# A change to a kernel

A Trainium2 kernel in raw Bass. Each change is traced through the code before it is run; then its result is given, and at the end why.

## The inputs

The reference program's inputs, by name, type and shape:

~~~text
x: float32 [16, 64, 64, 96]
L0_conv_W1: float32 [384, 96]
L0_conv_b1: float32 [384]
L0_conv_W2: float32 [96, 384]
L0_conv_b2: float32 [96]
L0_conv_coef: float32 [384, 3]
L1_conv_W_in: float32 [384, 96]
L1_conv_conv_w: float32 [192, 3]
L1_conv_conv_b: float32 [192]
L1_conv_W_x: float32 [38, 192]
L1_conv_W_dt: float32 [192, 6]
L1_conv_b_dt: float32 [192]
L1_conv_A_log: float32 [192, 16]
L1_conv_D: float32 [192]
L1_conv_W_out: float32 [96, 192]
~~~

## The kernel

This version passes the check below. Parts that the changes do not touch are left out, as marked.

~~~python
from contextlib import ExitStack
import numpy as np
import concourse.bass as bass
from concourse import mybir
F32 = mybir.dt.float32
BF16 = mybir.dt.bfloat16
ALU = mybir.AluOpType
ACT = mybir.ActivationFunctionType
NS, HH, WW, C = 16, 64, 64, 96
L = HH * WW
GROUP = 3
HID = 384
NF = HID // 128
GW, GH = 100, 98
NB = GW // 4
BC = 4 * GH
DI, DSTATE, RANK = 192, 16, 6
T = 512
NC8 = L // T
NJ, NQ = DI // 32, DSTATE // 4
NU = NJ * NQ
NG = NU // 3
NHC, NAV, NHS = 6, 8, 6
XB_H = 8
LEAD = 2
RING = 3
BATCH = 8
AT = {
    "pe": dict(pb=1, red=5),
    "act": dict(xn=8, mid=23, batch=BATCH + 6),
    "dve": dict(y0=15, y1=3),
    "pool": dict(u=23, bc=(16, 21), gate=4),
    "sp": dict(rd=(1, 2, 3, 5), ru=(6, 8, 10, 12), cs=(15, 16, 17, 18), dl=20, du=4, x1=21, out=14),
}
LAG = {"pe": 0, "act": 6, "dve": 3, "pool": 2, "sp": 1}
UNRINGED = ("SLD", "WLD", "DLD")
BATCHED = ("X", "Z", "DBC", "DT")
def s_steps():
    out = []
    for b in range(HH // XB_H):
        out += [("ST", b), ("SA", b), ("SB", b)]
    return out
def w_steps():
    out = []
    for b in range(NB + 3):
        if b < NB:
            out.append(("W_up", b))
        if 1 <= b <= NB:
            out += [("W_f", b - 1, f) for f in range(NF)]
        if b >= 3 and (b % 2 == 0 or b == NB + 2):
            out.append(("W_dn", (b - 3) // 2))
        if 2 <= b <= NB + 1:
            out.append(("W_2", b - 2))
    return out
def d_steps():
    return [(h, k) for k in range(NC8) for h in ("D_lo", "D_hi")]
W_HEAD = 62
OFFSET = {"S": 2, "D": 1}
def even(steps, lo, hi):
    free = [p for p in range(lo, hi + 1) if not BATCH <= p % NU < BATCH + 2]
    return [(free[i * len(free) // len(steps)], st) for i, st in enumerate(steps)]
def mamba_rows(k, z_only=False):
    at = k * NU + BATCH
    x = [] if z_only else [("X", k, 0), ("X", k, 1)]
    rows = [(at, st) for st in x + [("Z", k, 0)]] + [(at + 1, ("Z", k, 1))]
    return rows + ([] if z_only else [(at + 5, ("DBC", k)), (at + 9, ("DT", k, 0)), (at + 9, ("DT", k, 1))])
def stage_rows(s, w_head, w_tail, d):
    rows, w = [], w_steps()
    if s:
        rows += [(0, ("SLD", 0))] + even(s_steps(), 3, 84) + [(90, ("SG1", 0)), (95, ("SG2", 0))]
    if w_head:
        rows += [(91, ("WLD", 0)), (100, ("WG", 0))] + even(w[:2], 100, 103) + even(w[2:W_HEAD], 105, NC8 * NU - 1)
    if w_tail:
        rows += even(w[W_HEAD:], 0, 86)
    if d:
        rows += [(88, ("DLD", 0)), (94, ("DG", 0))] + even(d_steps(), 96, 133) + [(138, ("DG1", 0)), (143, ("DG2", 0))]
    return rows
def padded(rows):
    rows = sorted(rows, key=lambda r: r[0])
    n = sum(st[0] not in UNRINGED for _, st in rows)
    return rows + [(rows[-1][0], ("PAD", i)) for i in range(-n % RING)]
def plan_of(kind):
    rows = stage_rows(kind in ("first", "full"), kind in ("first", "full"), kind in ("first", "full", "tail"),
                      kind in ("first", "full", "tail"))
    for k in range(NC8):
        if kind != "last" or k < NC8 - LEAD:
            rows += mamba_rows(k)
        elif k == NC8 - LEAD:
            rows += mamba_rows(k, True)
        rows.append((k * NU + 7, ("PAD", -1) if kind == "first" and k == 0 else ("OUT", k)))
    if kind == "last":
        rows.append((NC8 * NU + 7, ("OUT", NC8)))
    return padded(rows)
def plan_before():
    rows = [r for r in stage_rows(False, True, False, False) if r[0] > 140]
    for k in (NC8 - 2, NC8 - 1):
        rows += [r for r in mamba_rows(k) if not (k == NC8 - 2 and r[1][0] == "Z")]
    return padded(rows)
def head_before():
    return [st for p, st in stage_rows(True, True, False, False) if 90 <= p <= 140]
def alone(*streams):
    rows = []
    for steps in streams:
        rows += [(i / len(steps), st) for i, st in enumerate(steps)]
    return padded(rows)
def build(nc, A):
    ctx = ExitStack()
    with ctx:
        def sb(name, shape, dt=F32):
            return ctx.enter_context(nc.sbuf_tensor(name, shape, dt))
        def ps(name, shape):
            return ctx.enter_context(nc.psum_tensor(name, shape, F32))
        def sem(name):
            return ctx.enter_context(nc.semaphore(name))
        t1_d = nc.dram_tensor("t1_scratch", [NS, GW, HH * C], F32, kind="Internal").ap()
        v2_d = nc.dram_tensor("v2_scratch", [NS, HH, GW, C], F32, kind="Internal").ap()
        xt_d = nc.dram_tensor("xt_scratch", [NS, C, L], F32, kind="Internal").ap()
        x1_d = nc.dram_tensor("x1_scratch", [NS, C, L], F32, kind="Internal").ap()
        dl_d = nc.dram_tensor("delta_scratch", [2, DI, T], F32, kind="Internal").ap()
        du_d = nc.dram_tensor("deltax_scratch", [2, DI, T], F32, kind="Internal").ap()
        dc_d = nc.dram_tensor("c_scratch", [2, DSTATE, T], F32, kind="Internal").ap()
# ... lines 122 to 141 left out
        wo = sb("wo", [C, 2, C])
        nega = sb("nega", [128, NQ, NJ])
        dskip = sb("dskip", [C, 2])
        selb = sb("selb", [C, NQ, 128], BF16)
        rsel = sb("rsel", [128, 32])
        xb = sb("xb", [128, 2, 4, C])
# ... lines 148 to 173 left out
        x1o = sb("x1o", [C, T])
        xn = sb("xn", [C, 2, T + 2])
        xcs = sb("xcs", [C, 4, 2, T])
        zs = sb("zs", [C, 2, 2, T])
        dlt = sb("dlt", [C, 2, T])
        dbc = sb("dbc", [128, T])
        bc3 = sb("bc3", [C, 4, T], BF16)
        rep_d = sb("rep_d", [128, 2, NJ, T])
        rep_u = sb("rep_u", [128, 2, NJ, T])
        cs = sb("cs", [128, 2, NQ, T])
        av = sb("av", [128, NAV, T])
        hs = sb("hs", [128, NHS, T])
        hc = sb("hc", [128, NHC, T])
        w2t = hc[:, 0, 0:NF * C].rearrange("p (f c) -> p f c", f=NF)
        cwb = hs[0:C, 0:2, :].rearrange("p a b -> p (a b)")[:, 0:2 * C * 3]
        winx = hs[0:C, 2, 0:DI]
        sels = hs[0:C, 5, :]
        coef = hs[:, 3, 0:3 * NF].rearrange("p (f k) -> p f k", f=NF)
        fcst = hs[:, 4, 0:NF]
        state = sb("state", [128, NG, 3])
        zero_state = sb("zero_state", [128, 1])
        os_ = sb("os_", [128, 4, C])
        cb = ps("cb", [128, RING, 512])
        b3 = ps("b3", [128, 3, 512])
        pb = ps("pb", [128, 512])
        py = ps("py", [128, 512])
        ld_w = sem("ld_w")
        sp_passed = sem("sp_passed")
        zset = sem("zset")
        setup_v = sem("setup_v")
        setup_a = sem("setup_a")
        pe_conv = sem("pe_conv")
        cb_free = [sem(f"cb_free{i}") for i in range(RING)]
        xb_ld = [sem("xb_ld0"), sem("xb_ld1")]
        t1_st = sem("t1_st")
        t1_ld = [sem("t1_ld0"), sem("t1_ld1")]
        v2_st = [sem("v2_st0"), sem("v2_st1")]
        rr_ld = [sem("rr_ld0"), sem("rr_ld1")]
        xs_bn = sem("xs_bn")
        xt_st = sem("xt_st")
        xt_ld = [sem("xt_ld0"), sem("xt_ld1")]
# ... lines 215 to 224 left out
        act_xn = sem("act_xn")
        pool_u = sem("pool_u")
        pool_bc = sem("pool_bc")
        act_mid = sem("act_mid")
        act_hi = sem("act_hi")
        dl_st = sem("dl_st")
        du_st = sem("du_st")
        dc_st = sem("dc_st")
        rd_ld = [sem("rd_ld0"), sem("rd_ld1")]
        ru_ld = [sem("ru_ld0"), sem("ru_ld1")]
        cs_ld = [sem("cs_ld0"), sem("cs_ld1")]
        pe_b = sem("pe_b")
        act_a = sem("act_a")
        dve_bu = sem("dve_bu")
        dve_h = sem("dve_h")
        pool_st = sem("pool_st")
        pool_hc = sem("pool_hc")
        pe_red = sem("pe_red")
        dve_y = sem("dve_y")
        pool_y = sem("pool_y")
        out_st = sem("out_st")
        xtok = A["x"].rearrange("s h w c -> s (h w) c")
        otok = A["out"].rearrange("s h w c -> s (h w) c")
        def tok(ap, s, t0_, n):
            v = ap[bass.ds(s, 1), t0_:t0_ + n, :].rearrange("o t c -> (o t) c")
            return v.rearrange("(i p) c -> p i c", p=128)
        loads = [
            (up_w[:, :, :], A["up_w"]), (up_h[:, :], A["up_h"]), (dn_h[:, :], A["dn_h"]),
            (dn_w[:, :], A["dn_w"]), (ident[:, :], A["ident"]), (gavg[:, :], A["gavg"]),
            (w1t[:, :], A["W1T"]), (w2t[:, :, :], A["W2T"].rearrange("(f p) c -> p f c", p=128)),
            (g2[:, 0, :, 0:C], A["W1"].rearrange("(f p) c -> p f c", p=128)),
            (b1t[:, :], A["b1"]),
            (coef[:, :, :], A["coef"].rearrange("(f p) k -> p f k", p=128)),
            (b2t[:, :], A["b2"].rearrange("(c o) -> c o", o=1)),
            (winx, A["WinT"][:, 0:DI]), (winz[:, :], A["WinT"][:, DI:2 * DI]),
            (wo[:, :, :], A["WoT"].rearrange("(t p) e -> p t e", p=C)),
            (nega[:, :, :], A["A_lay"]),
            (dskip[:, :], A["D"]),
            (sels, A["sel"][:, 0:NQ * 128]),
            (rsel[:, :], A["rsel"]),
            (cwb, A["conv_w"].rearrange("p t k -> (p t k)").partition_broadcast(C)), (tapb[:, :], A["conv_b"]),
# ... lines 266 to 271 left out
        N_FREE = len(loads) - 2
        HEAD = w_steps()[:W_HEAD] + [("WLD", 0), ("WG", 0)]
        SETUP_STEPS = 3
        N_SETUP = 12
        BEFORE = [alone([("SLD", 0)] + s_steps() + [("SG1", 0), ("SG2", 0)]),
                  alone([("WLD", 0), ("WG", 0)] + w_steps(), [("SLD", 0)] + s_steps()),
                  alone([("DLD", 0), ("DG", 0)] + d_steps() + [("DG1", 0), ("DG2", 0)], head_before()), plan_before()]
        FIRST, FULL, TAIL, LAST = [plan_of(kind) for kind in ("first", "full", "tail", "last")]
        LOOPS = NS - 2
        def ringed(plan):
            return sum(st[0] not in UNRINGED for _, st in plan)
        UF = ringed(FULL)
        starts = [SETUP_STEPS]
# ... lines 285 to 287 left out
        base_tail = base_full + LOOPS * UF
        assert ringed(FIRST) == UF and UF % RING == 0 and all(v % RING == 0 for v in starts)
        class Steps:
            def __init__(self, plan, base, thirds, s, prev=None, whole_w=False):
                self.plan, self.base, self.thirds, self.s, self.prev = plan, base, thirds, s, prev
                self.whole_w = whole_w
                self.at = {st: i for i, st in enumerate(st for _, st in plan if st[0] not in UNRINGED)}
            def find(self, st, user):
                if st in self.at and (st not in HEAD or user in HEAD or self.whole_w):
                    return self.at[st]
                before = {p: i for i, p in enumerate(p for _, p in self.prev if p[0] not in UNRINGED)}
                return before[st] - len(before)
            def sample(self, st):
                if st[0][0] == "W":
                    return self.s + (2 if st in HEAD and not self.whole_w else 1)
                return self.s + OFFSET[st[0][0]]
            def done(self, i):
                return count(pe_conv, self.base + i + 1)
            def freed(self, i):
                return count(cb_free[i % RING], self.thirds + (i // RING + 1))
            def freed_all(self, steps):
                last = [max([i for i in steps if i % RING == p], default=None) for p in range(RING)]
                return [(cb_free[p], self.freed(i)) for p, i in enumerate(last) if i is not None]
        def run(when, unit_fn, step_fn, a_fn, c_fn):
            def iteration(st, chunks, units, last=False):
                todo = list(st.plan)
                for k in chunks:
                    for n in range(NU):
                        if units and k < NC8:
                            unit_fn(st.s, k, n)
                        c_fn(st, k, n)
                        if not (last and k + LEAD >= NC8):
                            a_fn(st, k, n)
                        while todo and when(todo[0]) <= k * NU + n:
                            step_fn(st, todo.pop(0)[1])
                for _, step in todo:
                    step_fn(st, step)
            for plan, base, s, whole_w in zip(BEFORE[:3], starts, (-2, -1, -1), (False, True, False)):
                st = Steps(plan, base, base // RING, s, None, whole_w)
                for _, step in plan:
                    step_fn(st, step)
            iteration(Steps(BEFORE[3], starts[3], starts[3] // RING, -1, BEFORE[2]), (NC8 - 2, NC8 - 1), False)
            iteration(Steps(FIRST, base_full, base_full // RING, 0, BEFORE[3]), range(NC8), True)
            for s in range(1, LOOPS):
                base = base_full + s * UF
                iteration(Steps(FULL, base, base // RING, s, FULL), range(NC8), True)
            iteration(Steps(TAIL, base_tail, base_tail // RING, NS - 2, FULL), range(NC8), True)
            base = base_tail + ringed(TAIL)
            iteration(Steps(LAST, base, base // RING, NS - 1, TAIL), range(NC8 + 1), True, last=True)
        def count(sm, v):
            return max(v, 0)
        def ahead(s, k):
            return (s, k + LEAD) if k + LEAD < NC8 else (s + 1, k + LEAD - NC8)
        block = ctx.enter_context(nc.Block())
        @block.sync
        def _(sp):
# ... lines 344 to 349 left out
            def load_xb(x, b):
                sp.dma_start(xb[:, b % 2], tok(xtok, x, b * T, T)).then_inc(xb_ld[b % 2], 16)
            def load_t1(w, m):
                src = t1_d[bass.ds(w, 1)].rearrange("o w f -> (o w f)").rearrange(
                    "(i p c) -> p i c", p=128, c=C)[:, 5 * m:5 * m + 5, :]
                sp.dma_start(t1r[:, m % 2], src).then_inc(t1_ld[m % 2], 16)
            def load_rr(d, m):
                src = v2_d[bass.ds(d, 1), 4 * m:4 * m + 4].rearrange("o h w c -> (o h) w c").rearrange(
                    "h w c -> w h c")
                sp.dma_start(rr[:, m % 2], src).then_inc(rr_ld[m % 2], 16)
            def load_xt(d, k):
                src = xt_d[bass.ds(d, 1), :, k * T:(k + 1) * T].rearrange("o c t -> (o c) t")
                sp.dma_start(xt[:, k % 2], src).then_inc(xt_ld[k % 2], 16)
            def step(st, key):
                name, b = key[:2]
                if name in BATCHED or name in ("OUT", "PAD"):
# ... lines 366 to 429 left out
            def load_x1c(s, k):
                for p in range(2):
                    sp.wait_ge(x1_st[p], count(x1_st[p], (s + 1) * 64))
                    sp.sem_inc(sp_passed, 1)
                sp.wait_ge(act_xn, count(act_xn, (s * NC8 + k) * 2))
                sp.sem_inc(sp_passed, 1)
                src = x1_d[bass.ds(s, 1), :, k * T:(k + 1) * T].rearrange("o c t -> (o c) t")
                sp.dma_start(x1c[:, :], src).then_inc(x1c_ld, 16)
            def load_x1o(s, k):
                src = x1_d[bass.ds(s, 1), :, k * T:(k + 1) * T].rearrange("o c t -> (o c) t")
                sp.dma_start(x1o[:, :], src).then_inc(x1o_ld, 16)
            def a_part(st, k, n):
                s2, k2 = ahead(st.s, k)
                G2 = s2 * NC8 + k2
# ... lines 444 to 457 left out
            def c_part(st, k, n):
                G = st.s * NC8 + k
                at = AT["sp"]
                if not ((G < -1 or G + 1 >= NS * NC8)):
                    p = (k + 1) % 2
                    if n == at["du"]:
                        sp.wait_ge(pool_u, count(pool_u, G + 2))
                        sp.sem_inc(sp_passed, 1)
                        sp.dma_start(du_d[p].rearrange("(t p) f -> p t f", p=C), dlt[:, :, :]).then_inc(du_st, 16)
                    if n == at["rd"][0]:
                        sp.wait_ge(dl_st, count(dl_st, (G + 2) * 16))
                        sp.sem_inc(sp_passed, 1)
                        sp.wait_ge(act_a, count(act_a, G * NU))
                        sp.sem_inc(sp_passed, 1)
                    if n == at["ru"][0]:
                        sp.wait_ge(du_st, count(du_st, (G + 2) * 16))
                        sp.sem_inc(sp_passed, 1)
                        sp.wait_ge(dve_bu, count(dve_bu, G * NG))
                        sp.sem_inc(sp_passed, 1)
                    if n == at["cs"][0]:
                        sp.wait_ge(dc_st, count(dc_st, (G + 2) * 16))
                        sp.sem_inc(sp_passed, 1)
                        sp.wait_ge(pool_hc, count(pool_hc, G * NU))
                        sp.sem_inc(sp_passed, 1)
                    for r in range(4):
                        rows = slice(32 * r, 32 * r + 32)
                        if n == at["rd"][r]:
                            sp.dma_start(rep_d[rows, p], dl_d[p].rearrange("(j p) f -> p j f", p=32))\
                                .then_inc(rd_ld[p], 16)
                        if n == at["ru"][r]:
                            sp.dma_start(rep_u[rows, p], du_d[p].rearrange("(j p) f -> p j f", p=32))\
                                .then_inc(ru_ld[p], 16)
                        if n == at["cs"][r]:
                            src = dc_d[p].rearrange("(q r) f -> r q f", r=4)[r].partition_broadcast(32)
                            sp.dma_start(cs[rows, p], src).then_inc(cs_ld[p], 16)
                if n == at["out"] and not (G < 1):
                    i = st.at[("OUT", k)]
                    sp.wait_ge(cb_free[i % RING], st.freed(i))
                    sp.sem_inc(sp_passed, 1)
                    k1, s1 = (k - 1) % NC8, st.s + (k - 1) // NC8
                    sp.dma_start(tok(otok, s1, k1 * T, T), os_[:, :, :]).then_inc(out_st, 16)
                if n == at["out"] and k < NC8 and not (G < 0):
                    load_x1o(st.s, k)
            run(lambda row: row[0] + LAG["sp"], lambda s, k, n: None, step, a_part, c_part)
            sp.wait_ge(out_st, count(out_st, NS * NC8 * 16))
            sp.sem_inc(sp_passed, 1)
            sp.wait_ge(xt_st, count(xt_st, NS * 128))
            sp.sem_inc(sp_passed, 1)
            for p in range(2):
                for ld in (rd_ld, ru_ld, cs_ld):
                    sp.wait_ge(ld[p], count(ld[p], NS * NC8 // 2 * 64))
                    sp.sem_inc(sp_passed, 1)
        @block.tensor
        def _(pe):
# ... lines 512 to 521 left out
            pe.wait_ge(setup_a, count(setup_a, 2))
            def step(st, key):
                if key[0] in UNRINGED:
                    return
# ... lines 526 to 552 left out
                elif name in ("SG1", "DG1"):
                    v = int(name == "DG1")
                    pe.wait_ge(dve_d if v else dve_s, count(dve_d if v else dve_s, x * (5 if v else 4) + 1 + v))
                    mm = pe.matmul(bank[0:C, 0:1], gavg[:, :], mv[:, v, 0:1], start=True, stop=True)
                elif name in ("SG2", "DG2"):
                    v = int(name == "DG2")
                    pe.wait_ge(dve_d if v else dve_s, count(dve_d if v else dve_s, x * (5 if v else 4) + 3 + v))
                    mm = pe.matmul(bank[0:C, 0:1], gavg[:, :], vv[:, v:v + 1], start=True, stop=True)
                elif name == "WG":
# ... lines 562 to 565 left out
                elif name == "W_up":
                    for e in range(2):
                        i2 = 2 * b + e
                        m = i2 // 5
                        if i2 % 5 == 0 or e == 0:
                            pe.wait_ge(t1_ld[m % 2], count(t1_ld[m % 2], x * 80 + (m // 2 + 1) * 16))
                        mm = pe.matmul(bank[0:C, e * 2 * GH:(e + 1) * 2 * GH], t1r[:, m % 2, i2 % 5, :],
# ... lines 573 to 591 left out
                elif name in ("D_lo", "D_hi"):
                    hf = int(name == "D_hi")
                    m = 2 * b + hf
                    if hf == 0:
                        pe.wait_ge(xt_ld[b % 2], count(xt_ld[b % 2], x * 64 + (b // 2 + 1) * 16))
                    pe.wait_ge(rr_ld[m % 2], count(rr_ld[m % 2], x * 128 + (m // 2 + 1) * 16))
                    o = bank[0:C, 0:4 * 96].rearrange("c (h w) -> c h w", h=4)
                    pe.matmul(o[:, :, 0:WW], wtot[:, :],
                              xt[:, b % 2, hf * 256:hf * 256 + 256].rearrange("c (h w) -> c h w", h=4),
                              start=True, stop=False, skip_group_check=True)
                    for j in range(4):
# ... lines 603 to 605 left out
            def batched(st, key, bank):
                name, k = key[:2]
                s2, k2 = ahead(st.s, k)
                G2 = s2 * NC8 + k2
                if name == "X":
                    t = key[2]
                    pe.wait_ge(act_xn, count(act_xn, G2 * 2 + 2))
                    for tap in range(3):
                        mm = pe.matmul(bank[0:C, :], wtap[:, tap, t, :], xn[:, k2 % 2, tap:tap + T],
                                       start=(tap == 0), stop=(tap == 2))
                    return mm
                if name == "Z":
                    t = key[2]
                    return pe.matmul(bank[0:C, :], winz[:, C * t:C * t + C], xn[:, (k + 1) % 2, 2:T + 2],
                                     start=True, stop=True)
                if name == "DBC":
                    for t in range(2):
                        mm = pe.matmul(bank[:, :], wx[:, t, :], xcs[:, k2 % 4, t, :], start=(t == 0), stop=(t == 1))
                    return mm
                t = key[2]
                rows = slice(32 + 64 * t, 32 + 64 * t + RANK)
                return pe.matmul(bank[0:C, :], wdt[rows, C * t:C * t + C], dbc[rows, :], start=True, stop=True)
            def out(st, k, bank):
                G = st.s * NC8 + k
                p = (k - 1) % 4
                pe.wait_ge(pool_y, count(pool_y, G))
                pe.wait_ge(x1o_ld, count(x1o_ld, G * 16))
                for b in range(4):
                    tb = slice(128 * b, 128 * b + 128)
                    o = bank[:, C * b:C * b + C]
                    for t in range(2):
                        pe.matmul(o, xcs[:, p, t, tb], wo[:, t, :], start=(t == 0), stop=False)
                    mm = pe.matmul(o, x1o[:, tb], ident[0:C, 0:C], start=False, stop=True)
                return mm
            def spread_b(G, k, g):
                if g == 0:
                    pe.wait_ge(pool_bc, count(pool_bc, G * 2 + 2))
                pe.wait_ge(dve_bu, count(dve_bu, G * NG + g))
                pe.matmul(pb[:, :], selb[:, g % NQ, :], bc3[:, k % 4, :], start=True, stop=True).then_inc(pe_b, 1)
            def reduce(s, k, g):
                G = s * NC8 + k
                hf, q = g // NQ, g % NQ
                pe.wait_ge(pool_hc, count(pool_hc, G * NU + 3 * g + 3))
                if q == 0:
                    pe.wait_ge(dve_y, count(dve_y, G * 2 + hf))
                for j in range(3):
                    mm = pe.matmul(py[32 * j:32 * j + 32, :], rsel[:, :], hc[:, (3 * g + j) % NHC, :],
                                   start=(q == 0), stop=(q == NQ - 1), skip_group_check=True)
                mm.then_inc(pe_red, 1)
            def unit(s, k, n):
                G = s * NC8 + k
                if G == 0 and n == 0:
                    spread_b(G, k, 0)
                if n % 3 == AT["pe"]["pb"]:
                    if n // 3 + 1 < NG:
                        spread_b(G, k, n // 3 + 1)
                    elif not (G + 1 == NS * NC8):
                        spread_b(G + 1, k + 1, 0)
                if n % 3 == AT["pe"]["red"] % 3 and n >= AT["pe"]["red"]:
                    reduce(s, k, (n - AT["pe"]["red"]) // 3)
            def c_part(st, k, n):
                G = st.s * NC8 + k
                late = n + NU - AT["pe"]["red"]
                if late < NU and late % 3 == 0 and not (G < 1):
                    reduce(st.s + (k - 1) // NC8, (k - 1) % NC8, late // 3)
            run(lambda row: row[0], unit, step, lambda st, k, n: None, c_part)
        @block.scalar
        def _(act):
            act.wait_ge(ld_w, count(ld_w, 16 * len(loads)))
            act.activation(nega[:, :, :], nega[:, :, :], ACT.Exp).then_inc(setup_a, 1)
            act.activation(selb[:, :, :].rearrange("p q m -> p (q m)"), sels, ACT.Copy).then_inc(setup_a, 1)
            act.wait_ge(setup_v, count(setup_v, N_SETUP))
            def step(st, key):
                if key[0] in UNRINGED or key[0] in ("PAD", "SG1", "SG2", "WG", "DG", "DG1", "DG2"):
                    return
                name, b = key[:2]
# ... lines 682 to 687 left out
                if name == "OUT":
                    G = st.s * NC8 + b
                    act.wait_ge(out_st, count(out_st, (G - 1) * 16))
                    act.wait_ge(pe_conv, st.done(i))
                    act.activation(os_[:, :, :].rearrange("p b c -> p (b c)"), bank[:, 0:4 * C], ACT.Copy).then_inc(fr, 1)
                    return
                x = st.sample(key)
                out = None
                if name in ("SA", "SB"):
                    par = int(name == "SB")
# ... lines 698 to 709 left out
                elif name == "ST":
                    act.wait_ge(xt_st, count(xt_st, x * 128 + b * 16))
                    act.wait_ge(xs_bn, count(xs_bn, x * 8 + b))
                    out, src = xs[:, :], bank[0:C, :]
                if out is not None:
                    act.wait_ge(pe_conv, st.done(i))
                    act.activation(out, src, ACT.Copy).then_inc(fr, 1)
                elif name == "W_f":
                    f = key[2]
                    act.wait_ge(pe_conv, st.done(i))
                    if b == 0 and f == 0:
                        w = st.find(("WG", 0), key)
                        act.wait_ge(cb_free[w % RING], st.freed(w))
                    act.activation(g2[:, b % 2, f, :], bank[:, 0:BC], ACT.Square, bias=b1a[:, f:f + 1]).then_inc(fr, 1)
                elif name in ("D_lo", "D_hi"):
                    hf = int(name == "D_hi")
                    act.wait_ge(pe_conv, st.done(i))
                    if b == 0:
                        g = st.find(("DG", 0), key)
                        act.wait_ge(cb_free[g % RING], st.freed(g))
                    act.wait_ge(x1_st[b % 2], count(x1_st[b % 2], x * 64 + (b // 2) * 16))
                    act.wait_ge(x1_bn, count(x1_bn, x * 8 + b - 1))
                    act.activation(x1s[:, b % 2, 256 * hf:256 * hf + 256].rearrange("c (h w) -> c h w", h=4),
                                   bank[0:C, 0:384].rearrange("c (h w) -> c h w", h=4)[:, :, 0:WW],
                                   ACT.Identity, bias=cst[:, 0:1]).then_inc(fr, 1)
            def batched(st, key, i):
                name, k = key[:2]
                s2, k2 = ahead(st.s, k)
                G2 = s2 * NC8 + k2
                bank = cb[0:C, i % RING, :]
                full = cb[:, i % RING, :]
                fr = cb_free[i % RING]
                if name == "X":
                    t = key[2]
                    act.wait_ge(pe_conv, st.done(i))
                    act.activation(xcs[:, k2 % 4, t, :], bank, ACT.Silu, bias=tapb[:, t:t + 1]).then_inc(fr, 1)
                elif name == "Z":
                    t = key[2]
                    act.wait_ge(pool_y, count(pool_y, G2 - LEAD))
                    act.wait_ge(pe_conv, st.done(i))
                    act.activation(zs[:, (k + 1) % 2, t, :], bank, ACT.Silu).then_inc(fr, 1)
                elif name == "DBC":
                    act.wait_ge(dc_st, count(dc_st, G2 * 16))
                    act.wait_ge(pe_conv, st.done(i))
                    act.wait_ge(pool_bc, count(pool_bc, G2 * 2))
                    act.activation(bc3[0:DSTATE, k2 % 4, :], full[0:DSTATE, :], ACT.Copy).then_inc(act_hi, 1)
                    act.activation(dbc[:, :], full, ACT.Copy).then_inc(fr, 1)
                else:
                    t = key[2]
                    act.wait_ge(du_st, count(du_st, G2 * 16))
                    act.wait_ge(pe_conv, st.done(i))
                    act.activation(dlt[:, t, :], bank, ACT.Softplus, bias=bdt[:, t:t + 1]).then_inc(fr, 1)
            def unit(s, k, n):
                G = s * NC8 + k
                j = 3 * (n // 12) + n % 3
                q = n // 3 % NQ
                if n == 0:
                    act.wait_ge(rd_ld[k % 2], count(rd_ld[k % 2], s * (4 * 64) + (k // 2 + 1) * 64))
                act.wait_ge(dve_h, count(dve_h, G * NU + n + 1 - NAV))
                act.activation(av[:, n % NAV, :], rep_d[:, k % 2, j, :], ACT.Exp, scale=nega[:, q, j:j + 1])\
                    .then_inc(act_a, 1)
            def a_part(st, k, n):
                if n == AT["act"]["mid"]:
                    s2, k2 = ahead(st.s, k)
                    act.wait_ge(pool_bc, count(pool_bc, (s2 * NC8 + k2) * 2 + 1))
                    act.activation(bc3[64:64 + DSTATE, k2 % 4, :], dbc[64:64 + DSTATE, :], ACT.Copy).then_inc(act_mid, 1)
                if n != AT["act"]["xn"]:
                    return
                s2, k2 = ahead(st.s, k)
                G2 = s2 * NC8 + k2
                if k2 == 0:
                    act.wait_ge(dve_d, count(dve_d, s2 * 5 + 5))
                    act.wait_ge(pool_d, count(pool_d, s2 + 1))
                    act.activation(gna[:, :], gn1[:, :], ACT.Copy).then_inc(act_gn, 1)
                    act.wait_ge(act_gn, count(act_gn, s2 + 1))
                act.wait_ge(act_xn, count(act_xn, G2 * 2))
                act.activation(xn[:, k2 % 2, 0:2], zero2[:, :] if k2 == 0 else xn[:, (k2 - 1) % 2, T:T + 2], ACT.Copy)\
                    .then_inc(act_xn, 1)
                act.wait_ge(x1c_ld, count(x1c_ld, (G2 + 1) * 16))
                act.activation(xn[:, k2 % 2, 2:T + 2], x1c[:, :], ACT.Identity,
                               bias=gna[:, 1:2], scale=gna[:, 0:1]).then_inc(act_xn, 1)
            def when(row):
                if row[1][0] in ("X", "Z"):
                    return row[1][1] * NU + AT["act"]["batch"]
                return row[0] + LAG["act"]
            run(when, unit, step, a_part, lambda st, k, n: None)
        @block.vector
        def _(dve):
            dve.memset(wx[:, :, :], 0.0).then_inc(zset, 1)
            dve.memset(bc3[:, :, :], 0.0).then_inc(zset, 1)
            dve.memset(mhalf[:, :], -0.5)
            dve.memset(zero_state[:, :], 0.0)
            dve.memset(zero2[:, :], 0.0).then_inc(zset, 1)
            dve.wait_ge(ld_w, count(ld_w, 16 * len(loads)))
            n_set = [0]
            def setup(ins):
                n_set[0] += 1
                ins.then_inc(setup_v, 1)
                dve.wait_ge(setup_v, count(setup_v, n_set[0]))
            for f in range(NF):
                setup(dve.tensor_scalar(g2[:, 1, f, 0:C], w2t[:, f, :], coef[:, f, 1:2], None, ALU.mult))
            setup(dve.tensor_tensor(fcst[:, :], b1t[:, :], coef[:, :, 1], ALU.mult))
            setup(dve.tensor_tensor(fcst[:, :], fcst[:, :], coef[:, :, 0], ALU.add))
            for f in range(NF):
                setup(dve.tensor_scalar(w2c[:, f, :], w2t[:, f, :], coef[:, f, 2:3], None, ALU.mult))
            for tap in range(3):
                setup(dve.tensor_tensor(wtap[:, tap, :, :], winx.rearrange("c (t p) -> c t p", t=2),
                                        cwb.rearrange("c (p t k) -> c k t p", t=2, k=3)[:, tap], ALU.mult))
            dve.wait_ge(setup_a, count(setup_a, 2))
            setup(dve.tensor_scalar(nega[:, :, :], nega[:, :, :], -1.0, None, ALU.mult))
            dve.wait_ge(pe_conv, count(pe_conv, 3))
            dve.tensor_copy(wlin[:, :], cb[0:C, 0, 0:C]).then_inc(cb_free[0], 1)
            dve.tensor_tensor(cbase[:, :], cb[0:C, 1, 0:1], b2t[:, :], ALU.add).then_inc(cb_free[1], 1)
            dve.tensor_copy(spare[:, 2:3], cb[0:C, 2, 0:1]).then_inc(cb_free[2], 1)
            assert n_set[0] == N_SETUP
            def step(st, key):
                name, b = key[:2]
                if name in ("SLD", "WLD") or name in BATCHED or name == "OUT":
                    return
                if name == "DLD":
                    x = st.sample(key)
                    dve.wait_ge(dve_w, count(dve_w, x * 2 + 2))
                    dve.scalar_tensor_tensor(out=wtot[:, :], in0=wlin[:, :], scalar=gnd[:, 0:1], in1=ident[0:C, 0:C],
                                             op0=ALU.mult, op1=ALU.add).then_inc(dve_d, 1)
                    return
                i = st.at[key]
# ... lines 836 to 849 left out
                elif name in ("SG1", "DG1"):
                    v = int(name == "DG1")
                    sm, c0 = (dve_d, x * 5 + 1) if v else (dve_s, x * 4)
                    dve.wait_ge(pe_conv, st.done(i))
                    dve.tensor_copy(mg[:, v:v + 1], bank[0:C, 0:1]).then_inc(fr, 1)
# ... lines 855 to 857 left out
                    dve.scalar_tensor_tensor(out=vv[:, v:v + 1], in0=dm[:, v:v + 1], scalar=dm[:, v:v + 1],
                                             in1=mv[:, v, 1:2], op0=ALU.mult, op1=ALU.add).then_inc(sm, 1)
                elif name in ("SG2", "DG2"):
                    v = int(name == "DG2")
                    sm, pl, gn = (dve_d, pool_d, gn1) if v else (dve_s, pool_s, gnx)
                    dve.wait_ge(pe_conv, st.done(i))
                    dve.tensor_scalar(ve[:, v:v + 1], bank[0:C, 0:1], 1e-5, None, ALU.add).then_inc(fr, 1)
                    dve.wait_ge(pl, count(pl, x + 1))
                    dve.scalar_tensor_tensor(out=gn[:, 1:2], in0=mg[:, v:v + 1], scalar=-1.0, in1=gn[:, 0:1],
                                             op0=ALU.mult, op1=ALU.mult).then_inc(sm, 1)
                elif name == "WG":
                    dve.wait_ge(dve_s, count(dve_s, x * 4 + 4))
                    dve.wait_ge(pe_conv, st.done(i))
                    dve.tensor_scalar(w1a[:, :], w1t[:, :], gnx[:, 0:1], None, ALU.mult).then_inc(dve_w, 1)
                    dve.tensor_copy(gnd[:, :], gnx[:, :]).then_inc(dve_w, 1)
                    dve.tensor_tensor(b1a[:, :], bank[:, 0:NF], b1t[:, :], ALU.add).then_inc(fr, 1)
                elif name == "DG":
                    dve.wait_ge(pe_conv, st.done(i))
                    dve.tensor_tensor(cst[:, :], bank[0:C, 0:1], cbase[:, :], ALU.add).then_inc(fr, 1)
                elif name == "D_hi":
                    for bank_free, n_free in st.freed_all([i, st.find(("D_lo", b), key)]):
# ... lines 879 to 882 left out
                        dve.memset(dm[:, 1:2], 0.0)
                        dve.bn_aggr(mv[:, 1, :], bst[:, 1].rearrange("c a b -> c (a b)")).then_inc(dve_d, 1)
            def unit(s, k, n):
                G = s * NC8 + k
                hf, g, q = n // 12, n // 3, n // 3 % NQ
                if n == 0:
                    dve.wait_ge(ru_ld[k % 2], count(ru_ld[k % 2], s * (4 * 64) + (k // 2 + 1) * 64))
                if n % 3 == 0:
                    dve.wait_ge(pe_b, count(pe_b, G * NG + g + 1))
                    dve.wait_ge(dve_h, count(dve_h, G * NU + n))
                    dve.tensor_tensor(b3[:, :, :], rep_u[:, k % 2, 3 * hf:3 * hf + 3, :],
                                      pb[:, None, :].broadcast_to([128, 3, T]), ALU.mult).then_inc(dve_bu, 1)
                    dve.wait_ge(pool_st, count(pool_st, G * NG + g + 1 - NHS // 3))
                    dve.wait_ge(dve_bu, count(dve_bu, G * NG + g + 1))
                dve.wait_ge(act_a, count(act_a, G * NU + n + 1))
                start = state[:, g, n % 3:n % 3 + 1] if k > 0 else zero_state[:, 0:1]
                dve.tensor_tensor_scan(hs[:, n % NHS, :], av[:, n % NAV, :], b3[:, n % 3, :], start, ALU.mult, ALU.add)\
                    .then_inc(dve_h, 1)
                if n == AT["dve"]["y0"]:
                    skip(G, k, 0)
            def skip(G, k, hf):
                dve.wait_ge(pe_red, count(pe_red, G * NG + (hf + 1) * NQ))
                dve.scalar_tensor_tensor(out=xcs[:, k % 4, hf, :], in0=xcs[:, k % 4, hf, :], scalar=dskip[:, hf:hf + 1],
                                         in1=py[0:C, :], op0=ALU.mult, op1=ALU.add).then_inc(dve_y, 1)
            def c_part(st, k, n):
                G = st.s * NC8 + k
                if n == AT["dve"]["y1"] and not (G < 1):
                    skip(G - 1, (k - 1) % NC8, 1)
            run(lambda row: row[0] + LAG["dve"], unit, step, lambda st, k, n: None, c_part)
        @block.gpsimd
        def _(pool):
            pool.wait_ge(zset, count(zset, 3))
            def step(st, key):
                if key[0] in ("SG2", "DG2"):
                    v = int(key[0] == "DG2")
                    x = st.sample(key)
                    i = st.at[key]
                    pool.wait_ge(cb_free[i % RING], st.freed(i))
                    if v:
                        pool.wait_ge(act_gn, count(act_gn, x))
                    gn = gn1 if v else gnx
                    pool.tensor_tensor(gn[:, 0:1], ve[:, v:v + 1], mhalf[:, :], ALU.pow)\
                        .then_inc(pool_d if v else pool_s, 1)
            def unit(s, k, n):
                G = s * NC8 + k
                g = n // 3
                if n == 0:
                    pool.wait_ge(cs_ld[k % 2], count(cs_ld[k % 2], s * (4 * 64) + (k // 2 + 1) * 64))
                if n % 3 == 0:
                    pool.wait_ge(pe_red, count(pe_red, G * NG + g + 1 - NHC // 3))
                pool.wait_ge(dve_h, count(dve_h, G * NU + n + 1))
                pool.tensor_tensor(hc[:, n % NHC, :], hs[:, n % NHS, :], cs[:, k % 2, g % NQ, :], ALU.mult)\
                    .then_inc(pool_hc, 1)
                if n % 3 == 2:
                    pool.tensor_copy(state[:, g, :], hs[:, n % NHS - 2:n % NHS + 1, T - 1]).then_inc(pool_st, 1)
            def a_part(st, k, n):
                if n in AT["pool"]["bc"]:
                    s2, k2 = ahead(st.s, k)
                    G2 = s2 * NC8 + k2
                    if st.s >= 0:
                        pool.wait_ge(pool_hc, count(pool_hc, (G2 - LEAD) * NU + n + 1))
                    else:
                        pool.wait_ge(pool_s, count(pool_s, 2))
                        pool.wait_ge(pool_u, count(pool_u, G2))
                    if n == AT["pool"]["bc"][0]:
                        i = st.at[("DBC", k)]
                        pool.wait_ge(cb_free[i % RING], st.freed(i))
                        pool.tensor_tensor(dbc[64:64 + DSTATE, :], dbc[0:DSTATE, :], bc3[0:DSTATE, k2 % 4, :], ALU.subtract)\
                            .then_inc(pool_bc, 1)
                    else:
                        pool.wait_ge(act_mid, count(act_mid, G2 + 1))
                        pool.tensor_tensor(bc3[32:32 + DSTATE, k2 % 4, :], dbc[64:64 + DSTATE, :],
                                           bc3[64:64 + DSTATE, k2 % 4, :], ALU.subtract).then_inc(pool_bc, 1)
                    pool.wait_ge(pool_bc, count(pool_bc, G2 * 2 + 1 + AT["pool"]["bc"].index(n)))
                if n == AT["pool"]["u"]:
                    s2, k2 = ahead(st.s, k)
                    G2 = s2 * NC8 + k2
                    pool.wait_ge(dl_st, count(dl_st, (G2 + 1) * 16))
                    pool.tensor_tensor(dlt[:, :, :], dlt[:, :, :], xcs[:, k2 % 4], ALU.mult).then_inc(pool_u, 1)
            def c_part(st, k, n):
                G = st.s * NC8 + k
                if n == AT["pool"]["gate"] and G >= 1:
                    pool.wait_ge(dve_y, count(dve_y, G * 2))
                    pool.tensor_tensor(xcs[:, (k - 1) % 4], xcs[:, (k - 1) % 4], zs[:, (k - 1) % 2], ALU.mult).then_inc(pool_y, 1)
            run(lambda row: row[0] + LAG["pool"], unit, step, a_part, c_part)
def resampling():
    k = np.arange(-31, 32)
    def up(n):
        j, w = np.arange(n)[:, None], np.arange(64)[None, :]
        a = np.exp(2j * np.pi * k * (j / n - w / 64)[..., None]).sum(-1).real
        return (a + 2 * np.cos(2 * np.pi * 32 * j / n) * (-1.0) ** w) / 64
    def down(n):
        i, j = np.arange(64)[:, None], np.arange(n)[None, :]
        a = np.exp(2j * np.pi * k * (i / 64 - j / n)[..., None]).sum(-1).real
        return (a + np.cos(2 * np.pi * 32 * j / n) * (-1.0) ** i) / n
    up_w = np.zeros((128, 2, GW), np.float32)
    up_h = np.zeros((128, 2 * GH), np.float32)
    for r in range(2):
        up_w[64 * r:64 * r + 64, r] = up(GW).T
        up_h[64 * r:64 * r + 64, GH * r:GH * r + GH] = up(GH).T
    dn_w = np.zeros((GW, 96), np.float32)
    dn_w[:, 0:64] = down(GW).T
    return up_w, up_h, down(GH).T.astype(np.float32), dn_w
def selectors():
    sel = np.zeros((96, 2 * NQ, 128), np.float32)
    for q in range(2 * NQ):
        for m in range(128):
            for part in range(3):
                sel[32 * part + 4 * q + m // 32, q, m] = 1
    rsel = np.tile(np.eye(32, dtype=np.float32), (4, 1))
    return sel.reshape(96, -1), rsel
def kernel(**inputs):
# ... lines 995 to 1000 left out
    arrays = {
# ... lines 1002 to 1007 left out
        "b_dt": g["L1_conv_b_dt"], "D": g["L1_conv_D"].reshape(2, C).T, "WoT": g["L1_conv_W_out"].T,
        "A_lay": g["L1_conv_A_log"].reshape(NJ, 32, NQ, 4).transpose(3, 1, 2, 0).reshape(128, NQ, NJ),
        "up_w": up_w, "up_h": up_h, "dn_h": dn_h, "dn_w": dn_w, "sel": sel, "rsel": rsel,
        "ident": np.eye(128, dtype=np.float32),
# ... lines 1012 to 1015 left out
    aps = {k[3:]: nc.dram_tensor(k, a.shape, mybir.dt.from_np(a.dtype), kind="ExternalInput").ap()
           for k, a in arrays.items()}
    aps["out"] = nc.dram_tensor("out", (NS, HH, WW, C), F32, kind="ExternalOutput").ap()
# ... lines 1019 to 1022 left out
~~~

## The check

Each version is built for the chip and then run in the instruction-level simulator with its race detector on. The run must end, and the outputs must be finite and agree with the reference within bounds. A version can fail by a data race, a semaphore race, a deadlock, NaN or inf, wrong values, a read of memory that it has not written, or a refusal by the build. The simulator fills memory that was never written with NaN and refuses most reads of bytes that still belong to an earlier tile.

## Change 1, to the kernel above

~~~diff
--- before.py
+++ after.py
@@ -27,9 +27,9 @@
 BATCH = 8
 AT = {
     "pe": dict(pb=1, red=5),
-    "act": dict(xn=8, mid=23, batch=BATCH + 6),
-    "dve": dict(y0=15, y1=3),
-    "pool": dict(u=23, bc=(16, 21), gate=4),
+    "act": dict(xn=8, y=(20, 8), d=16, mid=23, batch=BATCH + 6),
+    "dve": dict(),
+    "pool": dict(u=23, bc=(16, 21), y=(17, 5)),
     "sp": dict(rd=(1, 2, 3, 5), ru=(6, 8, 10, 12), cs=(15, 16, 17, 18), dl=20, du=4, x1=21, out=14),
 }
 LAG = {"pe": 0, "act": 6, "dve": 3, "pool": 2, "sp": 1}
@@ -193,6 +193,7 @@
         state = sb("state", [128, NG, 3])
         zero_state = sb("zero_state", [128, 1])
         os_ = sb("os_", [128, 4, C])
+        yv = sb("yv", [C, T])
         cb = ps("cb", [128, RING, 512])
         b3 = ps("b3", [128, 3, 512])
         pb = ps("pb", [128, 512])
@@ -240,8 +241,10 @@
         pool_st = sem("pool_st")
         pool_hc = sem("pool_hc")
         pe_red = sem("pe_red")
-        dve_y = sem("dve_y")
+        act_y = sem("act_y")
+        act_d = sem("act_d")
         pool_y = sem("pool_y")
+        pool_g = sem("pool_g")
         out_st = sem("out_st")
         xtok = A["x"].rearrange("s h w c -> s (h w) c")
         otok = A["out"].rearrange("s h w c -> s (h w) c")
@@ -628,7 +631,7 @@
             def out(st, k, bank):
                 G = st.s * NC8 + k
                 p = (k - 1) % 4
-                pe.wait_ge(pool_y, count(pool_y, G))
+                pe.wait_ge(pool_g, count(pool_g, G * 2))
                 pe.wait_ge(x1o_ld, count(x1o_ld, G * 16))
                 for b in range(4):
                     tb = slice(128 * b, 128 * b + 128)
@@ -647,7 +650,7 @@
                 hf, q = g // NQ, g % NQ
                 pe.wait_ge(pool_hc, count(pool_hc, G * NU + 3 * g + 3))
                 if q == 0:
-                    pe.wait_ge(dve_y, count(dve_y, G * 2 + hf))
+                    pe.wait_ge(act_y, count(act_y, G * 2 + hf))
                 for j in range(3):
                     mm = pe.matmul(py[32 * j:32 * j + 32, :], rsel[:, :], hc[:, (3 * g + j) % NHC, :],
                                    start=(q == 0), stop=(q == NQ - 1), skip_group_check=True)
@@ -745,7 +748,7 @@
                     act.activation(xcs[:, k2 % 4, t, :], bank, ACT.Silu, bias=tapb[:, t:t + 1]).then_inc(fr, 1)
                 elif name == "Z":
                     t = key[2]
-                    act.wait_ge(pool_y, count(pool_y, G2 - LEAD))
+                    act.wait_ge(pool_g, count(pool_g, (G2 - LEAD) * 2))
                     act.wait_ge(pe_conv, st.done(i))
                     act.activation(zs[:, (k + 1) % 2, t, :], bank, ACT.Silu).then_inc(fr, 1)
                 elif name == "DBC":
@@ -792,7 +795,19 @@
                 if row[1][0] in ("X", "Z"):
                     return row[1][1] * NU + AT["act"]["batch"]
                 return row[0] + LAG["act"]
-            run(when, unit, step, a_part, lambda st, k, n: None)
+            def c_part(st, k, n):
+                if n == AT["act"]["d"] and 0 <= st.s * NC8 + k + 1 < NS * NC8:
+                    for hf in range(2):
+                        xc = xcs[:, (k + 1) % 4, hf, :]
+                        act.wait_ge(pool_u, count(pool_u, st.s * NC8 + k + 2))
+                        act.activation(xc, xc, ACT.Copy, scale=dskip[:, hf:hf + 1]).then_inc(act_d, 1)
+                G = st.s * NC8 + k - (AT["act"]["y"].index(n) if n in AT["act"]["y"] else 0)
+                if n in AT["act"]["y"] and not (G < 0) and not (n == AT["act"]["y"][0] and k == NC8):
+                    hf = AT["act"]["y"].index(n)
+                    act.wait_ge(pool_y, count(pool_y, G * 2 + hf))
+                    act.wait_ge(pe_red, count(pe_red, G * NG + (hf + 1) * NQ))
+                    act.activation(yv[:, :], py[0:C, :], ACT.Copy).then_inc(act_y, 1)
+            run(when, unit, step, a_part, c_part)
         @block.vector
         def _(dve):
             dve.memset(wx[:, :, :], 0.0).then_inc(zset, 1)
@@ -898,17 +913,7 @@
                 start = state[:, g, n % 3:n % 3 + 1] if k > 0 else zero_state[:, 0:1]
                 dve.tensor_tensor_scan(hs[:, n % NHS, :], av[:, n % NAV, :], b3[:, n % 3, :], start, ALU.mult, ALU.add)\
                     .then_inc(dve_h, 1)
-                if n == AT["dve"]["y0"]:
-                    skip(G, k, 0)
-            def skip(G, k, hf):
-                dve.wait_ge(pe_red, count(pe_red, G * NG + (hf + 1) * NQ))
-                dve.scalar_tensor_tensor(out=xcs[:, k % 4, hf, :], in0=xcs[:, k % 4, hf, :], scalar=dskip[:, hf:hf + 1],
-                                         in1=py[0:C, :], op0=ALU.mult, op1=ALU.add).then_inc(dve_y, 1)
-            def c_part(st, k, n):
-                G = st.s * NC8 + k
-                if n == AT["dve"]["y1"] and not (G < 1):
-                    skip(G - 1, (k - 1) % NC8, 1)
-            run(lambda row: row[0] + LAG["dve"], unit, step, lambda st, k, n: None, c_part)
+            run(lambda row: row[0] + LAG["dve"], unit, step, lambda st, k, n: None, lambda st, k, n: None)
         @block.gpsimd
         def _(pool):
             pool.wait_ge(zset, count(zset, 3))
@@ -960,10 +965,18 @@
                     pool.wait_ge(dl_st, count(dl_st, (G2 + 1) * 16))
                     pool.tensor_tensor(dlt[:, :, :], dlt[:, :, :], xcs[:, k2 % 4], ALU.mult).then_inc(pool_u, 1)
             def c_part(st, k, n):
-                G = st.s * NC8 + k
-                if n == AT["pool"]["gate"] and G >= 1:
-                    pool.wait_ge(dve_y, count(dve_y, G * 2))
-                    pool.tensor_tensor(xcs[:, (k - 1) % 4], xcs[:, (k - 1) % 4], zs[:, (k - 1) % 2], ALU.mult).then_inc(pool_y, 1)
+                if n not in AT["pool"]["y"]:
+                    return
+                hf = AT["pool"]["y"].index(n)
+                G = st.s * NC8 + k - hf
+                if G < 0 or (hf == 0 and k == NC8):
+                    return
+                xc = xcs[:, G % 4, hf, :]
+                pool.wait_ge(act_d, count(act_d, G * 2 + 2))
+                pool.wait_ge(act_y, count(act_y, G * 2 + hf + 1))
+                pool.tensor_tensor(xc, xc, yv[:, :], ALU.add).then_inc(pool_y, 1)
+                pool.wait_ge(pool_y, count(pool_y, G * 2 + hf + 1))
+                pool.tensor_tensor(xc, xc, zs[:, G % 2, hf, :], ALU.mult).then_inc(pool_g, 1)
             run(lambda row: row[0] + LAG["pool"], unit, step, a_part, c_part)
 def resampling():
     k = np.arange(-31, 32)
~~~

### Trace

1. The hunks in order.
- `AT`: ACT gains `y=(20, 8)` and `d=16`; DVE loses `y0`, `y1`; Pool's `gate` becomes `y=(17, 5)`.
- New SBUF `yv` [96, 512] fp32, 2048 bytes per partition.
- Semaphores: `dve_y` goes; `act_y`, `act_d`, `pool_g` arrive.
- PE `out` waits `pool_g` at G*2; PE `reduce` waits `act_y`.
- ACT `Z` waits `pool_g` at (G2-LEAD)*2.
- ACT gets a `c_part`: it scales `xcs` by `dskip` in place, and copies `py` to `yv`.
- DVE loses `skip` and its `c_part`.
- Pool adds `yv` into `xcs`, then multiplies by `zs`, per half.

2. Space. The growth is 2 KiB per partition, and the total cannot be formed because the allocations at lines 122 to 141 and 148 to 173 are left out. Net semaphores grow by two, against the 256 on the core, of which some are reserved. A small uncertainty stays on the SBUF side.

3. Chunk numbers of the scaling. The guard is `0 <= st.s * NC8 + k + 1 < NS * NC8`. First trip: s=-1, k=7 gives 0, slot `xcs[:, 0]`, wait `pool_u` >= 1. Pool raises `pool_u` to 1 at k=6, n=23, where `ahead(-1, 6)` is (0, 0). k=6 gives -1 and is skipped. Middle: G=9 scales chunk 10 (k=1, slot 2), wait `pool_u` >= 11, made by Pool at G=8, n=23. Last: G=126 scales chunk 127; G=127 gives 128 and is skipped. That is 128 chunks, 256 increments, and chunk G is covered by `act_d` >= 2G+2.

4. Does the in-place scaling overtake a reader that needs the unscaled `xcs`? The readers are PE's `DBC` matmul and Pool's `dlt * xcs`. The second is exactly what `pool_u` >= G+2 covers. ACT itself waited `pe_conv` for the `DBC` matmul before copying `dbc`, earlier in its queue. The chain to `pool_u` also passes through the `DT` matmuls reading `dbc`. The Silu write on ACT is complete by then, because `pool_u` rises only after Pool has read that data. Closed.

5. Is the ACT operand legal? `act.activation(xc, xc, ACT.Copy, scale=dskip[:, hf:hf + 1])` has an fp32 SBUF input and output and a [96, 1] pointer scale, all starting at partition 0. The ScalarE page gives scale as an immediate or a per-partition pointer. The tables page says that ids 4, 128 and 129 get Prelu / Copy / Reciprocal operand handling, without saying that a pointer scale is refused. Printed code uses a pointer scale with `Exp` and `Identity`, and only plain `Copy`. `dskip` is loaded and ACT waits for all of `ld_w`. No printed line refuses it; some doubt about the builder remains.

6. `py` and `yv` counts. `act_y` rises in the order (G,0), (G,1): half 0 at n=20 of chunk G, half 1 at n=8 of G+1. At n=8, `index(8)` is 1, so G becomes the previous chunk. First: G=0, n=20 waits `pool_y` >= 0 and `pe_red` >= 4. Then (k=1, n=8): `pool_y` >= 1, `pe_red` >= 8. Middle G=10 half 0: `pool_y` >= 20, `pe_red` >= 84. Last: k=8, n=8 gives G=127, `pool_y` >= 255, `pe_red` >= 1024; n=20 at k=8 is excluded. Every value is reached exactly once.

7. Can PE start a new group in `py` while ACT reads it? `reduce` with q=0 waits `act_y` >= 2G+hf, which is the preceding half's copy. ACT waits `pe_red` on the last matmul of the group. The bank passes between the two engines only through these waits, so no PSUM collision arises.

8. Can ACT overwrite `yv` under Pool's add? ACT waits `pool_y` >= 2G+hf, the preceding add. Pool waits `act_y` >= 2G+hf+1 before its add. `yv` is thus written before its first read and is handed over in both directions.

9. Pool's own pair: the add writes `xc`, `pool.wait_ge(pool_y, ... G * 2 + hf + 1)` follows, then the multiply. The GPSIMD page warns that consecutive Pool instructions are no barrier; the wait is present. All operands are SBUF, which Pool needs since it cannot reach PSUM.

10. Is `zs[:, G % 2, hf]` ready and safe? `Z` in chunk G-1 writes slot (k+1)%2 on ACT at position 14, before the `act_y` copy at (G, 20) in ACT's FIFO. For chunk 0 the `Z` row of s=-1, k=7 remains in `plan_before`. Overwriting for G+1 waits `pool_g` >= 2G, meaning both halves of G-1. Correct, as is `out`, which reads chunk G-1 after `pool_g` >= 2G.

11. What went with DVE's `skip`? Its waits on `pe_red` at n=15 and n=3. Could `hs`, `state` or `b3` have depended on them? `hs` and `state` wait `pool_st` at G*NG+g-1, which exceeds (G-1)*NG+g+1, the state of the previous chunk. `b3` is written and read by DVE alone with `dve_h` and `dve_bu`. `pb` is guarded by `pe_b` and `dve_bu`. Nothing printed leaned on the removed waits.

12. Slot reuse of `xcs`: `X` in chunk G writes slot (G+2)%4, last held by G-2. PE's `OUT` for G-2 ran in chunk G-1, before PE's `X` matmul in its queue, and ACT waits `pe_conv` for the latter. Pool's last write to that slot precedes it through `pool_g`. Closed.

13. Deadlock around n=5. Pool finishes unit 5 of G, then waits for ACT at n=8. ACT unit 8 needs `dve_h` >= 24G+1. Its `c_fn` runs before its steps at n=8, so only rows up to 1 must be consumed. It needs `pe_red` >= 8G, from PE's `c_part` at n=2 (late = 21, group 7), before which PE has issued rows up to 1. Ring reuse there needs rows no later than 1 freed, on ACT by n=7. PE unit 5 waits `act_y` >= 2G, the same copy, and `OUT` at row 7 waits `pool_g` from it; neither is needed by ACT at n=8. DVE can run to n=11 with Pool units through 5 done. No cycle.

14. Deadlock around n=17. Pool's `bc` at n=16 waits for ACT's `DBC` at 13+6=19, then Pool at 17 waits for ACT at 20. ACT unit 20 needs `dve_h` >= 24G+13; DVE needs `pool_st` only through group 2 for unit 12. `pe_red` >= 8G+4 comes from PE unit 14, which needs `pool_hc` >= 24G+12 and earlier rows up to 13, freed on ACT by 19. PE unit 17 waits for ACT at 20, and ACT's consumption of row 17 comes at 23. `Z` at 14 on ACT needs Pool at 5, already released by ACT at 8. `act_d` at n=16 needs Pool's n=23 of G-1, whose `dl_st` chain goes back to ACT's `DT` at n=23 of G-1. No edge turns backwards.

15. Tail. In the last plan, k=8: PE reduces group 7 at n=2, Pool waits at n=5 with G=127 (`act_d` >= 256, `act_y` >= 256), ACT copies at n=8, and PE's `OUT` 8 waits `pool_g` >= 256. All are reached.

16. Values. The result is (D*xcs + py)*zs, the same expression in fp32 as before, for each half. The left-out SP `a_part` lines 444 to 457 cannot be checked for other users of `pool_y`.

17. Weighing. No race, cycle or miscount was found. The riskiest new access is the in-place scaling of `xcs`, closed by `act.wait_ge(pool_u, ... k + 2)`. The remaining risks are the unseen space total and the pointer scale on `Copy`. The forecast is that the version passes.

Verdict before the run: it passes the check (chance of passing: 80 in 100).

### Result

The version passed the check.

## Why change 1 passed

A near version was refused by the build:

~~~text
ValueError: I-67996: Engine Pool is invalid for TensorScalarPtr instruction. Must be DVE. A scalar_tensor_tensor runs only on the Vector engine (DVE), and the compiler refuses the program. Use nc.vector.scalar_tensor_tensor
  line 974, in _: run(lambda row: row[0] + LAG["pool"], unit, step, a_part, c_part)
  line 332, in run: iteration(Steps(FIRST, base_full, base_full // RING, 0, BEFORE[3]), range(NC8), True)
  line 320, in iteration: c_fn(st, k, n)
  line 970, in c_part: pool.scalar_tensor_tensor(out=xc, in0=xc, scalar=dskip[:, hf:hf + 1], in1=yv[:, :],
~~~

From that version to this one:

~~~diff
--- before.py
+++ after.py
@@ -28,5 +28,5 @@
 AT = {
     "pe": dict(pb=1, red=5),
-    "act": dict(xn=8, y=(20, 8), mid=23, batch=BATCH + 6),
+    "act": dict(xn=8, y=(20, 8), d=16, mid=23, batch=BATCH + 6),
     "dve": dict(),
     "pool": dict(u=23, bc=(16, 21), y=(17, 5)),
@@ -243,4 +243,5 @@
         pe_red = sem("pe_red")
         act_y = sem("act_y")
+        act_d = sem("act_d")
         pool_y = sem("pool_y")
         pool_g = sem("pool_g")
@@ -796,4 +797,9 @@
                 return row[0] + LAG["act"]
             def c_part(st, k, n):
+                if n == AT["act"]["d"] and 0 <= st.s * NC8 + k + 1 < NS * NC8:
+                    for hf in range(2):
+                        xc = xcs[:, (k + 1) % 4, hf, :]
+                        act.wait_ge(pool_u, count(pool_u, st.s * NC8 + k + 2))
+                        act.activation(xc, xc, ACT.Copy, scale=dskip[:, hf:hf + 1]).then_inc(act_d, 1)
                 G = st.s * NC8 + k - (AT["act"]["y"].index(n) if n in AT["act"]["y"] else 0)
                 if n in AT["act"]["y"] and not (G < 0) and not (n == AT["act"]["y"][0] and k == NC8):
@@ -967,7 +973,7 @@
                     return
                 xc = xcs[:, G % 4, hf, :]
+                pool.wait_ge(act_d, count(act_d, G * 2 + 2))
                 pool.wait_ge(act_y, count(act_y, G * 2 + hf + 1))
-                pool.scalar_tensor_tensor(out=xc, in0=xc, scalar=dskip[:, hf:hf + 1], in1=yv[:, :],
-                                          op0=ALU.mult, op1=ALU.add).then_inc(pool_y, 1)
+                pool.tensor_tensor(xc, xc, yv[:, :], ALU.add).then_inc(pool_y, 1)
                 pool.wait_ge(pool_y, count(pool_y, G * 2 + hf + 1))
                 pool.tensor_tensor(xc, xc, zs[:, G % 2, hf, :], ALU.mult).then_inc(pool_g, 1)
~~~

The place most easily broken is the in-place scaling of `xcs`. ACT overwrites it with D·xcs, while Pool's `pool.tensor_tensor(dlt[:, :, :], dlt[:, :, :], xcs[:, k2 % 4], ALU.mult)` needs the unscaled data. The line that keeps this right is `act.wait_ge(pool_u, count(pool_u, st.s * NC8 + k + 2))`. For G=9 it scales chunk 10 and waits for 11, the increment of Pool's multiply for chunk 10. Pool then adds only after `pool.wait_ge(act_d, count(act_d, G * 2 + 2))`, which covers both scaled halves.

The near version did scale and add in one `pool.scalar_tensor_tensor(...)`. The build refused it: "Engine Pool is invalid for TensorScalarPtr instruction. Must be DVE." That rule comes from the message. The passing lines move the scaling to ACT as `ACT.Copy` with a pointer scale, and leave Pool a `tensor_tensor` add, the instruction kind it already used for its multiplies. `act_d` joins the two parts.

`yv` is handed over in both directions: ACT waits `pool_y` at 2G+hf before rewriting it, and Pool waits `act_y` at 2G+hf+1 before reading it. Removing either wait was not run.

On a chip. No chip run of this version is shown, and a pass in the simulator leaves that open.

The trace in hindsight. The forecast was right. Steps 3 and 4 decided it for the scaling, steps 6 to 9 for `py`, `yv` and Pool's pair. Step 13 is false in "DVE can run to n=11 with Pool units through 5 done": `pool_st` allows that, but DVE also waits `act_a` at 24G+n+1, and ACT standing at its n=8 copy has issued only units 0 to 8, so DVE stops after n=8. The absence of a cycle stands, since ACT unit 8 needs only `dve_h` 24G+1. The result settles step 5's doubt whether the builder takes a pointer scale on `Copy`, and step 2's doubt about space. Step 2 rested on left-out allocations, and step 16 named left-out SP lines.

To carry over. When a fused operation leaves DVE for other engines, check that each instruction kind is allowed on its new engine. If a part is done early and in place, check that its wait covers the last reader of the old value.
